# Filler warm-up matmuls added on TensorE at three points in the stage schedules of both layers

A Trainium2 kernel in raw Bass, reviewed for correctness before it was run.

## The reference

~~~python
import numpy as np
import jax
import jax.numpy as jnp
def _softmax(x, axis=-1):
    return jax.nn.softmax(x, axis=axis)
def _gelu(x):
    return jax.nn.gelu(x, approximate=True)
def _silu(x):
    return jax.nn.silu(x)
def _sigmoid(x):
    return jax.nn.sigmoid(x)
def _layernorm(x, axis=-1, eps=1e-05):
    m = jnp.mean(x, axis=axis, keepdims=True)
    v = jnp.var(x, axis=axis, keepdims=True)
    return (x - m) / jnp.sqrt(v + eps)
def _scatter_add(tgt, idx, src, axis=0):
    return tgt.at[idx].add(src)
def _segment_sum(src, seg, n):
    return jax.ops.segment_sum(src, seg, n)
kernel_name = 'mk_conv_preact_d2_conv_nhwc768_r4_8ce5f4'
def setup_inputs(seed: int=0):
    np.random.seed(seed)
    _w = jnp.asarray
    def _rec_inputs():
        import jax
        import jax.numpy as jnp
        _gk = jax.random.key(seed)
        x = -0.0005963 + 1.001 * jax.random.normal(jax.random.fold_in(_gk, 1), (1, 16, 16, 192), jnp.float32)
        return x
    x = _rec_inputs()
    def _L0_conv_setup():
        import jax, jax.numpy as jnp
        import numpy as np
        NUM_HEADS = 12
        HEAD_DIM = 16
        DIM = NUM_HEADS * HEAD_DIM
        EPS = 1e-05
        def layer_norm(x, g, b):
            m = jnp.mean(x, axis=-1, keepdims=True)
            v = jnp.mean(jnp.square(x - m), axis=-1, keepdims=True)
            return (x - m) * jax.lax.rsqrt(v + EPS) * g + b
        def dwconv3x3(x, w):
            return jax.lax.conv_general_dilated(x, w, window_strides=(1, 1), padding=[(1, 1), (1, 1)], dimension_numbers=('NHWC', 'HWIO', 'NHWC'), feature_group_count=x.shape[-1])
        key = jax.random.key(seed)
        ks = jax.random.split(key, 16)
        d = {}
        d['x'] = jax.random.normal(ks[0], (1, 16, 16, DIM), jnp.float32)
        d['w_qkv'] = jax.random.normal(ks[1], (3 * DIM, DIM), jnp.float32) * 0.02
        d['b_qkv'] = jnp.zeros((3 * DIM,), jnp.float32)
        d['w_pool_q'] = jax.random.normal(ks[2], (3, 3, 1, HEAD_DIM), jnp.float32) * 0.1
        d['w_pool_k'] = jax.random.normal(ks[3], (3, 3, 1, HEAD_DIM), jnp.float32) * 0.1
        d['w_pool_v'] = jax.random.normal(ks[4], (3, 3, 1, HEAD_DIM), jnp.float32) * 0.1
        d['g_q'] = jnp.ones((HEAD_DIM,), jnp.float32)
        d['b_q'] = jnp.zeros((HEAD_DIM,), jnp.float32)
        d['g_k'] = jnp.ones((HEAD_DIM,), jnp.float32)
        d['b_k'] = jnp.zeros((HEAD_DIM,), jnp.float32)
        d['g_v'] = jnp.ones((HEAD_DIM,), jnp.float32)
        d['b_v'] = jnp.zeros((HEAD_DIM,), jnp.float32)
        d['rel_pos_h'] = jax.random.normal(ks[5], (127, HEAD_DIM), jnp.float32) * 0.02
        d['rel_pos_w'] = jax.random.normal(ks[6], (127, HEAD_DIM), jnp.float32) * 0.02
        d['w_proj'] = jax.random.normal(ks[7], (DIM, DIM), jnp.float32) * 0.02
        d['b_proj'] = jnp.zeros((DIM,), jnp.float32)
        return d
    _L0_conv_all = _L0_conv_setup()
    _L0_conv_in = {k: v for k, v in _L0_conv_all.items() if k in ('w_qkv', 'b_qkv', 'w_pool_q', 'w_pool_k', 'w_pool_v', 'g_q', 'b_q', 'g_k', 'b_k', 'g_v', 'b_v', 'rel_pos_h', 'rel_pos_w', 'w_proj', 'b_proj')}
    del _L0_conv_all
    def _L1_conv_setup():
        import jax, jax.numpy as jnp
        import numpy as np
        NUM_HEADS = 12
        FACT_S = 1.0
        DIM = 192
        RANK = 16
        HGRID = 48
        def get_rel_pos(q_size, k_size, rel_pos):
            q_coords = jnp.arange(q_size)[:, None] * max(k_size / q_size, 1.0)
            k_coords = jnp.arange(k_size)[None, :] * max(q_size / k_size, 1.0)
            rel = (q_coords - k_coords + (k_size - 1) * max(q_size / k_size, 1.0)).astype(jnp.int32)
            return rel_pos[rel]
        key = jax.random.key(seed)
        ks = jax.random.split(key, 10)
        w = 1.0 / np.sqrt(DIM)
        return {'x': jax.random.normal(ks[0], (1, HGRID, HGRID, DIM), jnp.float32), 'qkv_w': jax.random.normal(ks[1], (DIM, 3 * DIM), jnp.float32) * w, 'qkv_b': jnp.zeros((3 * DIM,), jnp.float32), 'FacTu_w': jax.random.normal(ks[2], (DIM, RANK), jnp.float32) * w, 'q_facts_w': jax.random.normal(ks[3], (RANK, RANK), jnp.float32) * 0.25, 'v_facts_w': jax.random.normal(ks[4], (RANK, RANK), jnp.float32) * 0.25, 'FacTv_w': jax.random.normal(ks[5], (RANK, DIM), jnp.float32) * 0.25, 'rel_pos_h': jax.random.normal(ks[6], (2 * HGRID - 1, DIM // NUM_HEADS), jnp.float32) * 0.02, 'rel_pos_w': jax.random.normal(ks[7], (2 * HGRID - 1, DIM // NUM_HEADS), jnp.float32) * 0.02, 'proj_w': jax.random.normal(ks[8], (DIM, DIM), jnp.float32) * w, 'proj_b': jnp.zeros((DIM,), jnp.float32)}
    _L1_conv_all = _L1_conv_setup()
    _L1_conv_in = {k: v for k, v in _L1_conv_all.items() if k in ('qkv_w', 'qkv_b', 'FacTu_w', 'q_facts_w', 'v_facts_w', 'FacTv_w', 'rel_pos_h', 'rel_pos_w', 'proj_w', 'proj_b')}
    del _L1_conv_all
    return {'x': x, 'L0_conv_w_qkv': _L0_conv_in['w_qkv'], 'L0_conv_b_qkv': _L0_conv_in['b_qkv'], 'L0_conv_w_pool_q': _L0_conv_in['w_pool_q'], 'L0_conv_w_pool_k': _L0_conv_in['w_pool_k'], 'L0_conv_w_pool_v': _L0_conv_in['w_pool_v'], 'L0_conv_g_q': _L0_conv_in['g_q'], 'L0_conv_b_q': _L0_conv_in['b_q'], 'L0_conv_g_k': _L0_conv_in['g_k'], 'L0_conv_b_k': _L0_conv_in['b_k'], 'L0_conv_g_v': _L0_conv_in['g_v'], 'L0_conv_b_v': _L0_conv_in['b_v'], 'L0_conv_rel_pos_h': _L0_conv_in['rel_pos_h'], 'L0_conv_rel_pos_w': _L0_conv_in['rel_pos_w'], 'L0_conv_w_proj': _L0_conv_in['w_proj'], 'L0_conv_b_proj': _L0_conv_in['b_proj'], 'L1_conv_qkv_w': _L1_conv_in['qkv_w'], 'L1_conv_qkv_b': _L1_conv_in['qkv_b'], 'L1_conv_FacTu_w': _L1_conv_in['FacTu_w'], 'L1_conv_q_facts_w': _L1_conv_in['q_facts_w'], 'L1_conv_v_facts_w': _L1_conv_in['v_facts_w'], 'L1_conv_FacTv_w': _L1_conv_in['FacTv_w'], 'L1_conv_rel_pos_h': _L1_conv_in['rel_pos_h'], 'L1_conv_rel_pos_w': _L1_conv_in['rel_pos_w'], 'L1_conv_proj_w': _L1_conv_in['proj_w'], 'L1_conv_proj_b': _L1_conv_in['proj_b']}
def reference(x, L0_conv_w_qkv, L0_conv_b_qkv, L0_conv_w_pool_q, L0_conv_w_pool_k, L0_conv_w_pool_v, L0_conv_g_q, L0_conv_b_q, L0_conv_g_k, L0_conv_b_k, L0_conv_g_v, L0_conv_b_v, L0_conv_rel_pos_h, L0_conv_rel_pos_w, L0_conv_w_proj, L0_conv_b_proj, L1_conv_qkv_w, L1_conv_qkv_b, L1_conv_FacTu_w, L1_conv_q_facts_w, L1_conv_v_facts_w, L1_conv_FacTv_w, L1_conv_rel_pos_h, L1_conv_rel_pos_w, L1_conv_proj_w, L1_conv_proj_b):
    import jax
    import jax.numpy as jnp
    def _L0_conv_ref(x, w_qkv, b_qkv, w_pool_q, w_pool_k, w_pool_v, g_q, b_q, g_k, b_k, g_v, b_v, rel_pos_h, rel_pos_w, w_proj, b_proj):
        import jax, jax.numpy as jnp
        import numpy as np
        NUM_HEADS = 12
        HEAD_DIM = 16
        DIM = NUM_HEADS * HEAD_DIM
        EPS = 1e-05
        def layer_norm(x, g, b):
            m = jnp.mean(x, axis=-1, keepdims=True)
            v = jnp.mean(jnp.square(x - m), axis=-1, keepdims=True)
            return (x - m) * jax.lax.rsqrt(v + EPS) * g + b
        def dwconv3x3(x, w):
            return jax.lax.conv_general_dilated(x, w, window_strides=(1, 1), padding=[(1, 1), (1, 1)], dimension_numbers=('NHWC', 'HWIO', 'NHWC'), feature_group_count=x.shape[-1])
        B, H, W, _ = x.shape
        nh, hd = (NUM_HEADS, HEAD_DIM)
        scale = hd ** (-0.5)
        qkv = x @ w_qkv.T + b_qkv
        qkv = qkv.reshape(B, H, W, 3, nh, hd).transpose(3, 0, 4, 1, 2, 5)
        qkv = qkv.reshape(3, B * nh, H, W, hd)
        q, k, v = (qkv[0], qkv[1], qkv[2])
        q = layer_norm(dwconv3x3(q, w_pool_q), g_q, b_q)
        k = layer_norm(dwconv3x3(k, w_pool_k), g_k, b_k)
        v = layer_norm(dwconv3x3(v, w_pool_v), g_v, b_v)
        ori_q = q
        qf = q.reshape(B * nh, H * W, hd)
        kf = k.reshape(B * nh, H * W, hd)
        vf = v.reshape(B * nh, H * W, hd)
        attn = jnp.einsum('bqc,bkc->bqk', qf * scale, kf)
        coords = jnp.arange(H)
        rel_idx = coords[:, None] - coords[None, :] + (H - 1)
        Rh = rel_pos_h[rel_idx]
        Rw = rel_pos_w[rel_idx]
        r_q = qf.reshape(B * nh, H, W, hd)
        rel_h = jnp.einsum('bhwc,hkc->bhwk', r_q, Rh)
        rel_w = jnp.einsum('bhwc,wkc->bhwk', r_q, Rw)
        attn = attn.reshape(B * nh, H, W, H, W) + rel_h[:, :, :, :, None] + rel_w[:, :, :, None, :]
        attn = jax.nn.softmax(attn.reshape(B * nh, H * W, H * W), axis=-1)
        o = attn @ vf
        o = o.reshape(B * nh, H, W, hd) + ori_q
        o = o.reshape(B, nh, H, W, hd).transpose(0, 2, 3, 1, 4).reshape(B, H, W, nh * hd)
        return o @ w_proj.T + b_proj
    def _L1_conv_ref(x, qkv_w, qkv_b, FacTu_w, q_facts_w, v_facts_w, FacTv_w, rel_pos_h, rel_pos_w, proj_w, proj_b):
        import jax, jax.numpy as jnp
        import numpy as np
        NUM_HEADS = 12
        FACT_S = 1.0
        DIM = 192
        RANK = 16
        HGRID = 48
        def get_rel_pos(q_size, k_size, rel_pos):
            q_coords = jnp.arange(q_size)[:, None] * max(k_size / q_size, 1.0)
            k_coords = jnp.arange(k_size)[None, :] * max(q_size / k_size, 1.0)
            rel = (q_coords - k_coords + (k_size - 1) * max(q_size / k_size, 1.0)).astype(jnp.int32)
            return rel_pos[rel]
        B, H, W, C = x.shape
        nH = NUM_HEADS
        hd = C // nH
        scale = hd ** (-0.5)
        qkv = x @ qkv_w + qkv_b
        u = x @ FacTu_w
        new_q = u @ q_facts_w @ FacTv_w * FACT_S
        new_v = u @ v_facts_w @ FacTv_w * FACT_S
        qkv = qkv.at[..., :C].add(new_q).at[..., 2 * C:].add(new_v)
        qkv = qkv.reshape(B, H * W, 3, nH, hd).transpose(2, 0, 3, 1, 4)
        qkv = qkv.reshape(3, B * nH, H * W, hd)
        q, k, v = (qkv[0], qkv[1], qkv[2])
        attn = jnp.einsum('bqc,bkc->bqk', q * scale, k)
        Rh = get_rel_pos(H, H, rel_pos_h)
        Rw = get_rel_pos(W, W, rel_pos_w)
        r_q = q.reshape(B * nH, H, W, hd)
        rel_h = jnp.einsum('bhwc,hkc->bhwk', r_q, Rh)
        rel_w = jnp.einsum('bhwc,wkc->bhwk', r_q, Rw)
        attn = (attn.reshape(B * nH, H, W, H, W) + rel_h[:, :, :, :, None] + rel_w[:, :, :, None, :]).reshape(B * nH, H * W, H * W)
        attn = jax.nn.softmax(attn, axis=-1)
        out = attn @ v
        out = out.reshape(B, nH, H, W, hd).transpose(0, 2, 3, 1, 4).reshape(B, H, W, C)
        return out @ proj_w + proj_b
    def _gn(v, G=32, eps=1e-05):
        B_, H_, W_, C_ = v.shape
        g = v.reshape(B_, H_, W_, G, C_ // G)
        m = jnp.mean(g, axis=(1, 2, 4), keepdims=True)
        s = jnp.var(g, axis=(1, 2, 4), keepdims=True)
        return ((g - m) / jnp.sqrt(s + eps)).reshape(v.shape)
    def _ln_c(v, eps=1e-06):
        m = jnp.mean(v, axis=-1, keepdims=True)
        s = jnp.var(v, axis=-1, keepdims=True)
        return (v - m) / jnp.sqrt(s + eps)
    def _ln_t(v, eps=1e-05):
        m = jnp.mean(v, axis=-1, keepdims=True)
        s = jnp.var(v, axis=-1, keepdims=True)
        return (v - m) / jnp.sqrt(s + eps)
    def _to_tokens(v):
        B_, H_, W_, C_ = v.shape
        return v.reshape(B_, H_ * W_, C_)
    def _from_tokens(t, like):
        return t.reshape(like.shape)
    x = x + _L0_conv_ref(_gn(x), L0_conv_w_qkv, L0_conv_b_qkv, L0_conv_w_pool_q, L0_conv_w_pool_k, L0_conv_w_pool_v, L0_conv_g_q, L0_conv_b_q, L0_conv_g_k, L0_conv_b_k, L0_conv_g_v, L0_conv_b_v, L0_conv_rel_pos_h, L0_conv_rel_pos_w, L0_conv_w_proj, L0_conv_b_proj)
    x = x + _L1_conv_ref(_gn(x), L1_conv_qkv_w, L1_conv_qkv_b, L1_conv_FacTu_w, L1_conv_q_facts_w, L1_conv_v_facts_w, L1_conv_FacTv_w, L1_conv_rel_pos_h, L1_conv_rel_pos_w, L1_conv_proj_w, L1_conv_proj_b)
    return x
_drawn_inputs = setup_inputs
def setup_inputs(seed=0):
    import zlib
    import numpy as np
    out = dict(_drawn_inputs(seed))
    spreads = {'L0_conv_b_qkv': (0.0, 0.1),
     'L0_conv_g_q': (1.0, 0.2),
     'L0_conv_b_q': (0.0, 0.1),
     'L0_conv_g_k': (1.0, 0.6),
     'L0_conv_b_k': (0.0, 0.8),
     'L0_conv_g_v': (1.0, 0.6),
     'L0_conv_b_v': (0.0, 0.1),
     'L0_conv_b_proj': (0.0, 0.1),
     'L1_conv_qkv_b': (0.0, 0.1),
     'L1_conv_proj_b': (0.0, 0.1)}
    factors = {'L0_conv_w_pool_k': 2.7,
     'L0_conv_rel_pos_h': 8.0,
     'L0_conv_rel_pos_w': 8.0,
     'L1_conv_rel_pos_h': 2.893,
     'L1_conv_rel_pos_w': 3.014}
    for name, (base, spread) in spreads.items():
        noise = np.random.default_rng([zlib.crc32(name.encode()), seed]).standard_normal(out[name].shape)
        drawn = base * np.exp(spread * noise) if base else spread * noise
        out[name] = jnp.asarray(drawn.astype(out[name].dtype))
    for name, factor in factors.items():
        out[name] = (out[name] * factor).astype(out[name].dtype)
    return out
~~~

## The kernel before

This version passed the check below.

Parts that the change does not touch are left out, as marked.

~~~python
from contextlib import ExitStack
import concourse.bass as bass
from concourse import mybir
F32 = mybir.dt.float32
F32R = mybir.dt.float32r
ALU = mybir.AluOpType
ACT = mybir.ActivationFunctionType
AXX = mybir.AxisListType.X
SIDE = 16
TOK = SIDE * SIDE
DIM = 192
HEADS = 12
HD = DIM // HEADS
HALF = DIM // 2
GROUP = 6
QT = TOK // 128
HG = HEADS // 4
PAIRS = HEADS // 2
PARITY = (slice(0, 64), slice(64, 128))
REL = 2 * SIDE - 1
PADDED = SIDE + 2
TAPS = 9
EPS = 1e-5
D_SPLIT = 5
A, B, D, C, E = range(5)
PARTS = {
# ... lines 27 to 32 left out
ROWS = {A: 128, B: 128, D: 128, C: 128, E: 64}
ID0, CEN0, AVG0, SUM0 = 0, 128, 256, 384
NCST = SUM0 + 128
# ... lines 36 to 38 left out
MASK = 63
GRP0 = 65
NVEC = GRP0 + HALF
# ... lines 42 to 45 left out
def attention_blocks(nc, x_t, w_qkv0, w_qkv1, consts, hots, vectors, neg_hot, rel, lora, biases, v_bias1, w_proj, w_proj_q, out_t):
    with ExitStack() as ctx:
        def sb(name, shape, dt=F32):
            return ctx.enter_context(nc.sbuf_tensor(name, shape, dt))
        def sem(name):
            return ctx.enter_context(nc.semaphore(name))
# ... lines 52 to 108 left out
        bank = [ctx.enter_context(nc.psum_tensor(f"bank{i}", [128, 512], F32)) for i in range(8)]
        ring = [bank[1], bank[4], bank[6], bank[0]]
        key_banks = [bank[2], bank[3], bank[2], bank[3]] * 2 + [bank[2], bank[3], bank[4], bank[0]]
        pick_banks = {(0, 0): (bank[6], bank[0]), (0, 1): (bank[2],), (0, 2): (bank[5], bank[5]),
                      (1, 0): (bank[6], bank[0]), (1, 1): (bank[5], bank[3]), (1, 2): (bank[5], bank[5])}
        mt_ps = bank[2][0:66, 0:TOK]
        y_ps = [bank[7][0:HALF, 0:TOK], bank[6][0:HALF, 0:TOK]]
        rows_ps = [bank[7][:, 0:DIM], bank[6][:, 0:DIM]]
        o_ps = [bank[i][:, 0:TOK] for i in (5, 1, 5)]
        sum_ps = [bank[i][:, 0:TOK] for i in (5, 1, 3)]
        qkv_ps = [bank[i][:, 0:TOK] for i in range(5)]
        qkv1_ps = [bank[i][:, 0:TOK] for i in (0, 3, 2)]
        cen_ps = {t: bank[i][:, 0:TOK] for t, i in ((A, 0), (B, 5), (D, 5), (C, 7), (E, 7))}
        var_ps = {t: bank[i][:, c:c + TOK] for t, i, c in ((A, 1, 0), (B, 1, 0), (D, 5, TOK), (C, 7, TOK), (E, 7, TOK))}
        turn_ps, group_ps, v_ps = {C: bank[7], E: bank[7]}, bank[4][0:HALF], bank[7]
        ident = cst[:, ID0:ID0 + 128]
        centre = cst[:, CEN0:CEN0 + 128]
# ... lines 126 to 208 left out
        def unit_rel_src(g, r):
            return ring_bank(g, r)[0:32, :].rearrange("p (n j) -> p j n", j=2)
        lora_ps = [bank[i][0:HALF, 0:2 * DIM].rearrange("p (t n) -> p t n", t=2) for i in (3, 5)]
        block = ctx.enter_context(nc.Block())
        @block.sync
# ... lines 214 to 290 left out
        def _(act):
# ... lines 292 to 341 left out
            def first_stage(b, between={}):
# ... lines 343 to 347 left out
                move_k(b, 0)
            def stage(b, s, between={}):
                g = s - 1
                rel_high(b, s, 0)
# ... lines 352 to 381 left out
            def copy_lora():
                act.wait_ge(lora_t, 1)
                act.activation(lo_t[:], bank[5][0:16, 0:2 * DIM].rearrange("p (k n) -> p k n", k=2), ACT.Copy).then_inc(lora_c, 1)
            def set_picks():
                act.wait_ge(zeroed, 2)
# ... lines 387 to 427 left out
            tile_rstd(B)
            first_stage(0, {0: lambda: high(B)})
            move_q(0, 1)
            tile_stats(D)
            def d_and_c():
                high(D)
                tile_stats(C)
            stage(0, 1, {0: lambda: tile_rstd(D), 1: d_and_c, 2: lambda: move_q(0, 2), 3: lambda: tile_rstd(C)})
            stage(0, 2, {3: lambda: tile_stats(E)})
            last_stage(0)
            for t in range(2):
# ... lines 439 to 451 left out
            high1(D)
            stage(1, 1, {0: lambda: move_q(1, 2)})
            stage(1, 2)
            last_stage(1)
            act.wait_ge(y_done[1], 2)
            act.activation(rows_out[:, 1, :], rows_ps[1], ACT.Copy).then_inc(out_ready[1], 1)
        @block.vector
        def _(dve):
# ... lines 460 to 507 left out
            def o_norm(b, g):
# ... lines 509 to 517 left out
                else:
                    scaled_o.then_inc(normed[b], 1)
            def stage(b, s, between={}):
                rel_low(b, s, 0)
                if 2 in between:
# ... lines 523 to 586 left out
            k_in()
            stage(0, 0, {0: lambda: taps(D, 3, D_SPLIT)})
            add_lora(0)
            stage(0, 1, {0: lambda: normalise(D), 1: lambda: low(D)})
            normalise(C)
            stage(0, 2, {0: v_to_tokens, 2: lambda: move_k(0, 2)})
            normalise(E)
            o_norm(0, HG - 3)
# ... lines 595 to 613 left out
            low1(B)
            stage(1, 0)
            low1(D)
            v_in()
            stage(1, 1)
            move_k(1, 2)
            stage(1, 2)
            o_norm(1, HG - 3)
            o_norm(1, HG - 2)
# ... lines 623 to 626 left out
        def _(pe):
            warm_row = warm[:, 0:1]
            warm_again = bass.AP(warm_row.tensor, warm_row.offset, [list(warm_row.ap[0]), [0, 4], [1, 128]])
            def warm_up(n, to=bank[6]):
                for _ in range(n):
                    pe.matmul(to[:, :], warm[:], warm_again, start=True, stop=True)
# ... lines 633 to 659 left out
            def variance(t):
                r = ROWS[t]
                pe.wait_ge(squared, n_cen[t])
                pe.matmul(var_ps[t][0:r, :], average[0:r, 0:r], sq[0:r, t, :], start=True, stop=True).then_inc(varied, 1)
            def centre_tile(t):
                r = ROWS[t]
                if t == B:
# ... lines 667 to 680 left out
                mm.then_inc(centred, 1)
            def turn(t):
                r = ROWS[t]
                pe.wait_ge(full_set, n_cen[t])
# ... lines 685 to 687 left out
                mm.then_inc(v_turned, 1)
            def ring_free(b, g, n):
                if n < 4:
                    g, n = g - 1, n + 2
# ... lines 692 to 698 left out
                else:
                    pe.wait_ge(maxed[b], 4 * g + n - 1)
            def pick_unit(b, g, n):
                place, v = ((q_place, 0), (k_place, 2))[n]
                if (b, g) != (1, 1):
# ... lines 704 to 718 left out
            def rel_units(b, g):
                pe.wait_ge(moved_q[b], g + 1)
                if g == 0:
                    pe.wait_ge(rel_set, 2 * b + 2)
                ring_free(b, g, 0)
                ring_free(b, g, 1)
                if b == 0 and g == 0:
                    pe.wait_ge(padded, 5)
# ... lines 727 to 738 left out
            def score_pair(b, g, j):
                pair = 2 * g + j
                if j == 0:
                    pe.wait_ge(rel_l[b], 2 * g + 2)
                    if (g, 1) in pick_order[b]:
                        pe.wait_ge(moved_k[b], n_moved_k(b, g))
                    else:
                        pe.wait_ge(k_rows, 8 * 16)
                    pe.wait_ge(d_hot, 16)
                ring_free(b, g, 2 + 2 * j)
                ring_free(b, g, 3 + 2 * j)
                for q in range(QT):
                    cols = slice(q * 128, q * 128 + 128)
                    for part in range(2):
                        for r, rows in enumerate(PARITY):
                            mm = pe.matmul(ring_bank(g, 2 + 2 * j + r)[:, q * TOK:(q + 1) * TOK], (q2, r2)[part][rows, pair, cols],
                                           hot2[rows, :] if part else k2[rows, pair, :], start=(part == 0), stop=(part == 1))
                            if q == QT - 1 and part == 1:
                                mm.then_inc(scored[b], 1)
            def turn_maxima(b, g):
                pe.wait_ge(maxed[b], 4 * g + 4)
                if b == 0 and g == 0:
                    pe.wait_ge(id_set, 2)
                if b == 1 and g == 0:
                    pe.wait_ge(lo_set[1], 3)
                    pe.wait_ge(moved_k[1], 2)
                if g >= 1:
                    pe.wait_ge(exped[b], 4 * g - 1)
                for q in range(QT):
                    mm = pe.matmul(mt_ps[:, q * 128:(q + 1) * 128], mx[:, g, q, :], ident_r[:],
                                   start=True, stop=True)
                mm.then_inc(max_t[b], 1)
            def pair_by_key(b, g, j):
                pair, h = 2 * g + j, 4 * g + 2 * j
                if j == 0:
                    pe.wait_ge(max_c[b], g + 1)
                if b == 0 and h == 0:
                    pe.wait_ge(w1_set, 1)
                if h >= 1 and (g, j) != (HG - 1, 1):
                    pe.wait_ge(exped[b], h)
                for k in range(QT):
                    cols = slice(k * 128, k * 128 + 128)
                    for part in range(3):
                        for r, rows in enumerate(PARITY):
                            weights = (k2[rows, pair, cols], hot2[rows, cols], nhot_r[rows, j, :])[part]
                            moving = (q2[rows, pair, :], r2[rows, pair, :], mt[rows, g, :])[part]
                            mm = pe.matmul(key_banks[h + r][:, k * TOK:(k + 1) * TOK], weights, moving,
                                           start=(part == 0), stop=(part == 2))
                            if k == QT - 1 and part == 2:
                                mm.then_inc(keyed[b], 1)
            def weigh(b, g):
                pe.wait_ge(exped[b], 4 * g + 4)
                pe.wait_ge(v_set[b], 1 if b == 0 and g < HG - 1 else 2)
                if g == 0:
                    pe.wait_ge(moved_k[b], n_moved_k(b, HG - 1))
                if g == HG - 1:
                    pe.wait_ge(s_logged[b], 1)
                for k in range(QT):
                    for j in range(4):
                        mm = pe.matmul(o_ps[g][32 * j:32 * j + 32, :], va[:, k, 4 * g + j, :], pt[:, 4 * g + j, k, :],
                                       start=(k == 0), stop=(k == QT - 1), skip_group_check=True)
                mm.then_inc(weighed[b], 1)
            def spread_sums(b, g):
                pe.wait_ge(o_copied[b], g + 1)
                pe.matmul(sum_ps[g], sum_sel, os_[:, g, :], start=True, stop=True).then_inc(summed[b], 1)
            first_y = [[True, True]]
            def onto_y(b, t, weights, moving, stop=False):
                mm = pe.matmul(y_ps[t], weights, moving, start=first_y[b][t], stop=stop, skip_group_check=True)
                first_y[b][t] = False
                return mm
            def out_project(b, g, t):
                pe.wait_ge(normed[b], g + 1)
                pe.wait_ge(d_wp, 16)
                if b == 0:
                    mm = onto_y(b, t, wp[:, b, g, t * HALF:(t + 1) * HALF], on[:, g, :], stop=(g == HG - 1))
                else:
                    mm = pe.matmul(rows_ps[t], on[:, g, t * 128:(t + 1) * 128], wp[:, b, g, :], start=False,
                                   stop=(g == HG - 1), skip_group_check=True)
                if g == HG - 1:
                    mm.then_inc(y_done[b], 1)
            def q_project(t):
                pe.wait_ge(d_wpq, 16)
                if t == 0:
                    pe.wait_ge(v_set[0], 2)
                onto_y(0, t, wpq[:, t * HALF:(t + 1) * HALF], full[0:64, D, :])
            def direct_sums(b, g):
                pe.wait_ge(exped[b], 4 * g + 4)
                pe.wait_ge(zeroed, 3)
                for k in range(QT):
                    for j in range(4):
                        mm = pe.matmul(sum_ps[g][32 * j:32 * j + 32, :], ones[:, 0:32], pt[:, 4 * g + j, k, :],
                                       start=(k == 0), stop=(k == QT - 1), skip_group_check=True)
                mm.then_inc(summed[b], 1)
            def first_stage(b, between={}):
                pick_unit(b, 0, 0)
                if 0 in between:
                    between[0]()
                rel_units(b, 0)
                if b == 0:
                    pick_unit(0, 1, 0)
                pick_unit(b, 0, 1)
                if 1 in between:
                    between[1]()
                score_pair(b, 0, 0)
                score_pair(b, 0, 1)
                if 2 in between:
                    between[2]()
            def stage(b, s, between={}):
                g = s - 1
                rel_units(b, s)
                if 0 in between:
                    between[0]()
                turn_maxima(b, g)
                if 1 in between:
                    between[1]()
                pair_by_key(b, g, 0)
                if 2 in between:
                    between[2]()
                score_pair(b, s, 0)
                score_pair(b, s, 1)
                if 3 in between:
                    between[3]()
                pair_by_key(b, g, 1)
                if 4 in between:
                    between[4]()
                if g >= 1:
                    spread_sums(b, g - 1)
                if 5 in between:
                    between[5]()
            def add_input(b, t):
                if b == 0:
                    pe.wait_ge(add_set, 1)
                    pe.wait_ge(d_bias, 16)
                    pe.wait_ge(x_ones, 2)
                    if t == 0:
                        pe.wait_ge(v_set[0], 2)
                else:
                    pe.wait_ge(x_set, 2)
                    pe.wait_ge(v_set[1], 2)
                if t == 1:
                    pe.wait_ge(maxed[b], 4 * (HG - 1) + 1)
                if b == 0:
                    onto_y(b, t, add_w[:, b, t, :], xs[b][:, t, :])
                else:
                    for n in range(2):
                        pe.matmul(rows_ps[t][:, n * HALF:(n + 1) * HALF], xs[b][:, n, t * 128:(t + 1) * 128],
                                  add_w[:, b, n, :], start=(n == 0), stop=False, skip_group_check=True)
            def last_stage(b):
                g = HG - 1
                add_input(b, 1)
                turn_maxima(b, g)
                weigh(b, g - 1)
                if b == 0:
                    variance(E)
                pair_by_key(b, g, 0)
                if b == 0:
                    q_project(1)
                pair_by_key(b, g, 1)
                spread_sums(b, g - 1)
                if b == 0:
                    turn(E)
                out_project(b, 0, 1)
                if b == 0:
                    q_project(0)
                    add_input(0, 0)
                out_project(b, 0, 0)
                direct_sums(b, g)
                weigh(b, g)
                out_project(b, 1, 0)
                out_project(b, 1, 1)
                out_project(b, 2, 0)
                out_project(b, 2, 1)
            def lora_first():
                pe.wait_ge(d_lora, 16)
                for k in range(2):
                    mm = pe.matmul(bank[5][0:16, k * DIM:(k + 1) * DIM], lo_w[:, 2 * DIM + 16 * k:2 * DIM + 16 * k + 16],
                                   lo_w[:, 0:DIM], start=True, stop=True)
                mm.then_inc(lora_t, 1)
            def lora_second(k):
                pe.wait_ge(lora_c, 1)
                if k == 0:
                    pe.wait_ge(padded, n_padded[D])
                for t in range(2):
                    mm = pe.matmul(lora_ps[k][:, t, :], lo_t[:, k, t * HALF:(t + 1) * HALF], lo_w[:, DIM:2 * DIM],
                                   start=True, stop=True)
                mm.then_inc(lora_w, 1)
            pe.wait_ge(warm_set, 1)
            warm_up(8)
            group_sums(0)
            warm_up(5)
            pe.wait_ge(d_w0, 32)
            project(0, 0, A, w0)
            project(0, 1, B, w0)
            convolve(A, 0, 0, TAPS)
            lora_first()
            variance(A)
            project(0, 2, C, w0)
            project(0, 3, D, w0)
            centre_tile(B)
            project(0, 4, E, w0)
            variance(B)
            def c_first():
                convolve(C, 1, 2, 4)
                lora_second(0)
            def q_and_c():
                pick_unit(0, 2, 0)
                variance(C)
            first_stage(0, {0: lambda: convolve(C, 1, 0, 2), 1: c_first, 2: lambda: centre_tile(D)})
            stage(0, 1, {0: lambda: variance(D), 1: lambda: convolve(C, 1, 4, 6), 3: lambda: convolve(C, 1, 6, TAPS), 4: q_and_c})
            stage(0, 2, {1: lambda: pick_unit(0, 2, 1), 2: lambda: turn(C), 3: lambda: weigh(0, 0), 5: lambda: centre_tile(E)})
            last_stage(0)
            warm_up(5, bank[2])
            group_sums(1)
            lora_second(1)
            warm_up(3, bank[2])
            project(1, 0, A, w1)
            project(1, 1, B, w1)
            def project_v(q):
                pe.wait_ge(w1_set, 2)
                for k in range(2):
                    mm = pe.matmul(v_ps[:, q * DIM:(q + 1) * DIM], xn[:, k, q * 128:(q + 1) * 128],
                                   w1[:, k, 2 * DIM:3 * DIM], start=(k == 0), stop=(k == 1))
                if q == 1:
                    mm.then_inc(v_proj, 1)
            project_v(0)
            def second_picks():
                pick_unit(1, 1, 0)
                pick_unit(1, 1, 1)
            def last_q():
                pick_unit(1, 2, 0)
            def last_k():
                pick_unit(1, 2, 1)
                add_input(1, 0)
            first_stage(1, {0: lambda: project_v(1), 1: second_picks, 2: lambda: project(1, 2, D, w1)})
            stage(1, 1, {1: last_q, 4: last_k})
            stage(1, 2, {1: lambda: weigh(1, 0)})
            last_stage(1)
def shape_constants(np):
    cst = np.zeros((128, NCST), np.float32)
    r = np.arange(128)
    same = (r[:, None] // HD == r[None, :] // HD).astype(np.float32) / HD
    cst[:, ID0:ID0 + 128] = np.eye(128, dtype=np.float32)
    cst[:, CEN0:CEN0 + 128] = np.eye(128, dtype=np.float32) - same
    cst[:, AVG0:AVG0 + 128] = same
    c = np.arange(HALF)
    vec = np.zeros((128, NVEC), np.float32)
    vec[:HALF, GRP0:GRP0 + HALF] = (c[:, None] // GROUP == c[None, :] // GROUP) / np.float32(GROUP)
    cst[:, SUM0:SUM0 + 128] = r[:, None] == r[None, :] // 32 * 32 + HD
    t = np.arange(TOK)
    hots = np.zeros((128, TOK), np.float32)
    for k in range(SIDE):
        for first in range(0, 128, 32):
            hots[first + k] = t // SIDE == k
            hots[first + SIDE + k] = t % SIDE == k
    hot = np.zeros((128, 2, 128), np.float32)
    for j in range(2):
        hot[j, j] = hot[64 + j, j] = -1.0
    return cst, hots, hot.reshape(128, 256), vec
def kernel(**inputs):
    import numpy as np
    import concourse.bacc as bacc
    from concourse.bass_utils import run_bass_kernel_spmd
    a = {k: np.asarray(v) for k, v in inputs.items()}
    cst, hots, hot, vec = shape_constants(np)
    kind = {A: "q", B: "k", C: "v", E: "v"}
    for t, parts in PARTS.items():
        for n, (p, col, width) in enumerate(parts):
            name = "qk"[n] if t == D else kind[t]
            rep = width // HD
            taps = a[f"L0_conv_w_pool_{name}"].reshape(TAPS, HD)
            vec[p:p + width, TAP0 + 9 * t:TAP0 + 9 * t + TAPS] = np.tile(taps.T, (rep, 1))
            vec[p:p + width, BQKV0 + t] = a["L0_conv_b_qkv"][col:col + width]
            vec[p:p + width, LNG0 + t] = np.tile(a[f"L0_conv_g_{name}"], rep)
            vec[p:p + width, LNB0 + t] = np.tile(a[f"L0_conv_b_{name}"], rep)
            if t in (A, B, D):
                vec[p:p + width, BQKV1 + {A: 0, B: 1, D: 2}[t]] = a["L1_conv_qkv_b"][col:col + width]
    vec[:, MASK] = -(np.arange(128) % 2)
    vec[:, MASK + 1] = EPS
    rel = np.zeros((128, 4, REL), np.float32)
    for k, name in enumerate(("L0_conv_rel_pos_h", "L0_conv_rel_pos_w", "L1_conv_rel_pos_h", "L1_conv_rel_pos_w")):
        rel[:, k] = np.tile(np.repeat(a[name][REL - 1::-1].T, 4, axis=0), (2, 1))
    lora = np.concatenate([a["L1_conv_FacTu_w"].T, a["L1_conv_FacTv_w"], a["L1_conv_q_facts_w"], a["L1_conv_v_facts_w"]], 1)
    biases = np.zeros((1, 2 * DIM), np.float32)
    biases[0, :DIM], biases[0, DIM:] = a["L0_conv_b_proj"], a["L1_conv_proj_b"]
    w_proj = np.zeros((HG, 4, 32, 2, DIM), np.float32)
    w_t = a["L0_conv_w_proj"].T
    w_proj[:, :, :HD, 0] = w_t.reshape(HG, 4, HD, DIM)
    w_proj[:, :, :HD, 1] = a["L1_conv_proj_w"].reshape(HG, 4, HD, DIM)
    w_proj = w_proj.reshape(HG, 128, 2, DIM).transpose(1, 2, 0, 3)
    w_proj_q = w_t[128:]
    arrays = {
        "x_t": a["x"].reshape(TOK, DIM).T, "w_qkv0": a["L0_conv_w_qkv"].T, "w_qkv1": a["L1_conv_qkv_w"],
        "consts": cst, "hots": hots, "vectors": vec, "neg_hot": hot, "rel": rel, "lora": lora, "biases": biases,
        "v_bias1": np.broadcast_to(a["L1_conv_qkv_b"][2 * DIM:], (128, DIM)),
        "w_proj": w_proj, "w_proj_q": w_proj_q,
    }
    arrays = {k: np.ascontiguousarray(v) for k, v in arrays.items()}
    nc = bacc.Bacc("TRN2", target_bir_lowering=False, num_devices=1)
    args = [nc.dram_tensor(k, v.shape, F32, kind="ExternalInput").ap() for k, v in arrays.items()]
    out = nc.dram_tensor("out_t", (TOK, DIM), F32, kind="ExternalOutput").ap()
    attention_blocks(nc, *args, out)
    r = run_bass_kernel_spmd(nc, [arrays], core_ids=[0])
    y = r.results[0]["out_t"]
    return np.ascontiguousarray(y).reshape(1, SIDE, SIDE, DIM)
~~~

## The change

The change keeps the PE array busy in places where TensorE would otherwise wait on the other engines, so that its clock stays at the fast rate. It issues the existing `warm_up` matmul into a PSUM bank that is idle at that moment: `bank[1]` at the end of stage 1 of layer 0, `bank[6]` after `turn(C)` in stage 2, and `bank[2]` after the second picks of layer 1. The results are discarded. Where the bank is not already known to be free, a `ring_free` wait comes first.

~~~diff
--- before.py
+++ after.py
@@ -939,14 +939,19 @@
             variance(B)
             def c_first():
                 convolve(C, 1, 2, 4)
                 lora_second(0)
+            def turn_c():
+                turn(C)
+                warm_up(2, bank[6])
             def q_and_c():
                 pick_unit(0, 2, 0)
                 variance(C)
+                ring_free(0, 2, 0)
+                warm_up(1, bank[1])
             first_stage(0, {0: lambda: convolve(C, 1, 0, 2), 1: c_first, 2: lambda: centre_tile(D)})
             stage(0, 1, {0: lambda: variance(D), 1: lambda: convolve(C, 1, 4, 6), 3: lambda: convolve(C, 1, 6, TAPS), 4: q_and_c})
-            stage(0, 2, {1: lambda: pick_unit(0, 2, 1), 2: lambda: turn(C), 3: lambda: weigh(0, 0), 5: lambda: centre_tile(E)})
+            stage(0, 2, {1: lambda: pick_unit(0, 2, 1), 2: turn_c, 3: lambda: weigh(0, 0), 5: lambda: centre_tile(E)})
             last_stage(0)
             warm_up(5, bank[2])
             group_sums(1)
             lora_second(1)
@@ -963,8 +968,9 @@
             project_v(0)
             def second_picks():
                 pick_unit(1, 1, 0)
                 pick_unit(1, 1, 1)
+                warm_up(1, bank[2])
             def last_q():
                 pick_unit(1, 2, 0)
             def last_k():
                 pick_unit(1, 2, 1)
~~~

## The check

The check is the build for the chip, then a run in the instruction-level simulator with its race detector on. The run must end, and the outputs must be finite and agree with the reference within bounds. The ways it can end:

A. it passes
B. a data race: two accesses to the same memory (SBUF, PSUM or DRAM) that nothing orders, a PSUM bank conflict among them
C. a semaphore race: a wait that different increments can meet, or an increment or clear that is not ordered with a wait and can change what the wait sees
D. deadlock or hang: instructions wait on each other for ever, whether the build finds the cycle, the simulator stops, or the run times out
E. NaN or inf turns up in an output or on the way
F. wrong values: finite, but they differ from the reference by more than the check allows
G. a read of memory that was never written or still holds another tile's data, or an access out of bounds
H. the build refuses the kernel: no space, an operand or instruction that the hardware rules do not allow, or a check of the builder such as low-precision accumulation
I. the chip stops the program with an error

## The review, before the run

Each `warm_up` overwrites a whole bank (`to[:, :]`, 128 x 512 fp32) with `start=True`. On the facts of the Trainium skill's PSUM page, that also clears the accumulate bits of the whole bank. Three questions follow for each call: whether another engine can still be reading the bank, whether live data or an open accumulation group sits there, and whether the new wait can block.

**Ring mapping.** `ring = [bank[1], bank[4], bank[6], bank[0]]` serves six units per stage. `ring_free` steps back by `g - 1, n + 2`, which is four units, so unit (g, n) lies in ring slot (6g + n) mod 4. The phase agrees with `add_input`: it waits for `maxed` of 9, unit (2,2), before taking `bank[6]`, and (12 + 2) mod 4 = 2 is `bank[6]`.

**`bank[1]` in `q_and_c`.** This is the place that deserves the least trust, because it is the only call with a new wait.
- The last occupant is score unit (1,2), slot 8 mod 4 = 0, written by `score_pair(0, 1, 0)` earlier in the same stage. Its reader signals `maxed[0]`.
- `ring_free(0, 2, 0)` becomes (1, 2) and waits for `maxed[0]` of 4 + 2 - 1 = 5, exactly that unit's reduction.
- The next occupant is rel unit (2,0), issued later on the same engine by `rel_units(0, 2)`.
- `var_ps` of A and B were consumed before `bank[1]` joined the ring. `o_ps[1]` and `sum_ps[1]` are written only in `last_stage`.

**Deadlock from that wait.** After it, PE runs only the filler. `spread_sums` is skipped at g = 0. `rel_units(0, 2)` then waits on `moved_q` and makes the same `ring_free` call before its first matmul. `pick_unit(0, 2, 0)`, which feeds `moved_q`, is issued before the wait. No PE work that another engine needs is put behind a new condition.

**`bank[6]` in `turn_c`.** The occupant is score unit (1,4), slot 10 mod 4 = 2, free at `maxed[0]` of 7.
- No wait is added, but `turn_maxima(0, 1)` ran earlier in the stage with `pe.wait_ge(maxed[b], 4 * g + 4)`, which is 8. The reduction is therefore complete.
- The next user is `score_pair(0, 2, 0)`, which follows on PE and opens with `start=(part == 0)`.
- `y_ps[1]` also lies in `bank[6]`, but its group opens in `add_input(0, 1)` in `last_stage`, so no partial sum is cleared.
- Picks for (0,2) use `bank[5]` and `turn(C)` uses `bank[7]`.

**`bank[2]` in `second_picks`.**
- - The layer 0 users are `qkv_ps[2]`, `mt_ps`, the picks of (0,1) and `key_banks`. The last exponentials are covered by `weigh(0, 2)` waiting for `exped[0]` of 12. `mt_ps` is covered by the `max_c` wait of 3.
- `warm_up(5, bank[2])` and `warm_up(3, bank[2])` already used the bank after that point.
- In between, layer 1 uses banks 4, 5, 0, 3, 7, 6 and 1. `qkv1_ps[2]` is `bank[2]`, but `project(1, 2, D)` is the `between[2]` callback, after the scores, while `second_picks` is `between[1]`. The filler cannot erase the D projection.
- `turn_maxima(1, 0)` comes later still.

**Checked and found safe.**
- No semaphore increment is added, so every existing count stands.
- `warm` is initialised under `warm_set`, and the earlier version already reads it mid-kernel.
- The matmul shape and dtype match existing calls.
- Overwrites by later PE matmuls follow PE program order.
- Later readers wait on increments attached to those later matmuls.
- Score units write the full bank, and rel readers look only at rows `0:32`. No consumer relies on stale contents.
- `turn_c` is passed uncalled, as `between[2]()` requires.

The remaining risk is a reader in the omitted ACT or DVE lines that the bank tables do not show.

A 93%, B 3%, C 1%, D 1%, E 0.3%, F 0.7%, G 0.5%, H 0.4%, I 0.1%.

Forecast: A.

## The result

The version passed the check. It also gave the right result on a Trainium2 chip.

## An earlier try

An earlier version of this change failed with a data race:

~~~text
PsumBankConflict: PSUM bank conflict (core 0): Activation READ(bank3) and the earlier PE WRITE(bank3) both use PSUM bank 3, partitions 0-31, and nothing orders them: the earlier instruction is PE instruction #259 and engine Activation is only synchronized with PE instructions through #257. Two engines may not access one 2048-byte PSUM bank within the same 32-partition quadrant at the same time, reads included and whether or not their bytes overlap (here partitions 0-127 on PE and 0-127 on Activation): the bank is one single-ported RAM per partition and the hardware does not arbitrate. On trn2 the NEFF runs to completion and NRT reports TRAINIUM_NC_ERROR_TYPE_PSUM_COLLISION (NRT_EXEC_COMPLETED_WITH_ERR, code 1004), a colliding read can return corrupted data and a colliding Activation or DVE write is mostly dropped; measured for every pairing of a PE write, an Activation read or write and a DVE read or write in one block, clean across quadrants and across banks. Order the two with a semaphore wait, or put them on different banks. (neuron-cc's scheduler fences such pairs, in a pass concourse does not run; Tile serializes the accesses to each PSUM bank.)
[cut]
~~~

From that version to this one:

~~~diff
--- before.py
+++ after.py
@@ -936,23 +936,24 @@
             project(0, 3, D, w0)
             centre_tile(B)
             project(0, 4, E, w0)
             variance(B)
             def c_first():
                 convolve(C, 1, 2, 4)
                 lora_second(0)
             def turn_c():
                 turn(C)
-                warm_up(2, bank[5])
+                warm_up(2, bank[6])
             def q_and_c():
                 pick_unit(0, 2, 0)
                 variance(C)
-                warm_up(1, bank[3])
+                ring_free(0, 2, 0)
+                warm_up(1, bank[1])
             first_stage(0, {0: lambda: convolve(C, 1, 0, 2), 1: c_first, 2: lambda: centre_tile(D)})
             stage(0, 1, {0: lambda: variance(D), 1: lambda: convolve(C, 1, 4, 6), 3: lambda: convolve(C, 1, 6, TAPS), 4: q_and_c})
             stage(0, 2, {1: lambda: pick_unit(0, 2, 1), 2: turn_c, 3: lambda: weigh(0, 0), 5: lambda: centre_tile(E)})
             last_stage(0)
             warm_up(5, bank[2])
             group_sums(1)
             lora_second(1)
             warm_up(3, bank[2])
             project(1, 0, A, w1)
~~~

## Which parts matter

Each of these was run through the same check:

- the change without its part at lines 946 to 948 (from `first_stage(0, {0: lambda: convolve(C, 1, 0, 2), 1: c_first, 2: lambda`) of the kernel before: passed the check
- the change without its part at lines 967 to 967 (from `def last_q():`) of the kernel before: passed the check

## Why

The change adds discarded matmuls and one wait, so three failures are the ones to look for: a filler hits a bank that another engine still reads, a filler erases live data, or the new wait blocks. The printed code speaks against each, as far as the bank tables show; the ACT and DVE lines that read the banks are left out.

**`warm_up(1, bank[1])` in `q_and_c`.**
- `ring` has four banks and each stage takes six units. Unit (g, n) should therefore be in slot (6g + n) mod 4; `ring_bank` itself is left out, but the wait for 9 in `add_input` agrees. Unit (1,2) is 8 mod 4 = 0, which is `bank[1]`.
- `score_pair(0, 1, 0)` wrote that unit earlier in the same stage.
- `ring_free(0, 2, 0)` steps back to (1, 2) and waits for `maxed[0]` of 4 + 2 - 1 = 5, the count for that unit's maximum.
- The bank's next writer is `rel_units(0, 2)`, on the same engine and after the filler.
- Without the `ring_free` line, nothing printed orders the filler after the reader of unit (1,2). That variant is not run.

**No new deadlock.** After the filler, `stage(0, 1)` issues nothing more, because `spread_sums` needs `g >= 1`. `rel_units(0, 2)` then makes the same `ring_free(b, g, 0)` call before its first matmul. The new wait therefore puts at most the filler behind a new condition, and no other engine needs the filler.

**`warm_up(2, bank[6])` in `turn_c`.** The occupant is unit (1,4), slot 10 mod 4 = 2, released at `maxed[0]` of 7. `turn_maxima(0, 1)` comes earlier in `stage(0, 2)` and already waits for 4 * 1 + 4 = 8. The next writer is `score_pair(0, 2, 0)`, which follows on PE and opens with `start=(part == 0)`. `y_ps[1]` shares the bank, but its group opens only in `last_stage`.

**`warm_up(1, bank[2])` in `second_picks`.** `warm_up(3, bank[2])` already wrote this bank in the version before, which passed. Between that call and the new one, the bank tables send layer 1's work to other banks. `project(1, 2, D, w1)` does use `bank[2]`, but it is callback 2 of `first_stage`, while `second_picks` is callback 1.

**What the earlier try decides.** It placed the first filler in `bank[3]` and failed with "Activation READ(bank3) and the earlier PE WRITE(bank3)".
- In `stage(0, 1)` the filler stands after `pair_by_key(0, 0, 1)`, which fills `key_banks[2]` and `key_banks[3]`, that is `bank[2]` and `bank[3]`.
- The increments of `keyed` sit on that unit's own matmuls. They order the reader after the scores, but say nothing of a filler issued later. The filler had no wait of its own.
- It could also have overwritten the scores before they were read.

The same edit moved the second filler from `bank[5]` to `bank[6]`. Callback 1 of that stage, `pick_unit(0, 2, 1)`, uses `bank[5]`, so the old place looks unsafe too. The report names only bank 3, and the `bank[5]` filler alone is not run.

**Parts left out.** The change passes without its part at lines 946 to 948 and without its part at line 967, so neither part is needed for the other to be correct.

**Not settled.** The Activation code that read bank 3 is left out above; that it was the exponential of the fourth head is inferred. The gap between PE instructions #257 and #259 is not traced to particular calls. No timing is shown, so the gain is unknown.

## On a chip

This version also gave the right result on a Trainium2 chip, so the values are confirmed there. The Trainium skill's page "PSUM — Partial Sum Buffer" says the hardware does not arbitrate between engines on one bank, so the safety of the fillers rests on the waits in the code rather than on one clean run. Whether the fillers keep the PE clock fast is not shown by any run.

## The review in hindsight

The forecast of A was right. The deciding step was to map ring units to banks and then compute the count: `ring_free(0, 2, 0)` "waits for `maxed[0]` of 4 + 2 - 1 = 5, exactly that unit's reduction". The second was to see that `turn_maxima(0, 1)` already waits for 8, which covers the `bank[6]` filler that has no wait of its own.

The review gave least trust to the `q_and_c` filler. The earlier try failed at that same call, with another bank.

One line goes slightly further than the printed code: "No consumer relies on stale contents". The start flags of the matmuls in `rel_units` are in lines left out, so for `bank[1]` that claim rests on the run rather than on the reading.

## What to carry to other kernels

A discarded matmul is still a full PSUM write. For each one, find the last occupant of the bank, any accumulation group still open there, each engine that reads it, and a wait on each reader's signal earlier in PE's program. An increment on the producing matmul orders the reader after the data, but does not protect the data from a later write by the same producer; the bank 3 failure shows this. When a wait is moved earlier to make such a write safe, check that the engine would meet the same wait before its next useful instruction.
